# A change to a kernel

A Trainium2 kernel in raw Bass. Each change is traced through the code before it is run; then its result is given, and at the end why.

## The inputs

From the reference program:

~~~python
kernel_name = 'mk_decoder_postln_d1_seqx_r4_689a29'
~~~

The reference program's inputs, by name, type and shape:

~~~text
x: float32 [8, 256, 512]
fside_S2_0: float32 [256]
ctx_2048: float32 [8, 256, 512]
L0_attn_q1_w: float32 [512, 512]
L0_attn_k1_w: float32 [512, 512]
L0_attn_q2_w: float32 [512, 512]
L0_attn_k2_w: float32 [512, 512]
L0_attn_v_w: float32 [512, 512]
L0_attn_o_w: float32 [512, 512]
L0_attn_lambda_param: float32 [16]
L0_xattn_k: float32 [32, 512]
L0_ffn_w1: float32 [1365, 512]
L0_ffn_w3: float32 [1365, 512]
L0_ffn_w2: float32 [512, 1365]
~~~

## The kernel

This version passes the check below. Parts that the changes do not touch are left out, as marked.

~~~python
from contextlib import ExitStack
import numpy as np
import concourse.bass as bass
from concourse import mybir
F32 = mybir.dt.float32
F16 = mybir.dt.float16
I32 = mybir.dt.int32
ALU = mybir.AluOpType
ACT = mybir.ActivationFunctionType
AX = mybir.AxisListType.X
RMAX = bass.bass_isa.ReduceOp.max
RADD = bass.bass_isa.ReduceOp.add
ds = bass.ds
P = 128
B, S, D = 8, 256, 512
H, HD = 16, 32
KC = D // P
SB = S // P
PER_BLK = P // HD
NBLK = H // PER_BLK
FILTERS, CH = 32, 8
CUT = 2
NEAR = (KC - CUT) * P
# ... lines 24 to 33 left out
def wait(eng, sem, value):
    if not (isinstance(value, int) and value <= 0):
        eng.wait_ge(sem, value)
def wait_alone(eng, sem, value, passed):
    if not (isinstance(value, int) and value <= 0):
        eng.wait_ge(sem, value)
        if not isinstance(value, int):
            eng.sem_inc(passed, 1)
class Chain:
    def __init__(self, eng, sem, base=0, passed=None):
        self.eng, self.sem, self.base, self.passed, self.n = eng, sem, base, passed, 0
    def then(self, ins):
        self.n += 1
        ins.then_inc(self.sem, 1)
        wait_alone(self.eng, self.sem, self.base + self.n, self.passed)
RSQRT_STEPS = 1 + 1 + 3 * 4
def rsqrt(chain, eng, out, var, tmp):
    safe, square = (x[:] for x in tmp)
    chain.then(eng.tensor_scalar(safe, var, EPS, None, ALU.add))
    chain.then(eng.tensor_scalar(out.bitcast(I32), safe.bitcast(I32), -0.5, RSQRT_SEED, ALU.mult, ALU.add))
    for _ in range(3):
        chain.then(eng.tensor_tensor(square, out, out, ALU.mult))
        chain.then(eng.tensor_tensor(square, square, safe, ALU.mult))
        chain.then(eng.tensor_scalar(square, square, -0.5, 1.5, ALU.mult, ALU.add))
        chain.then(eng.tensor_tensor(out, out, square, ALU.mult))
def prepare(nc, t, d):
    with ExitStack() as ctx:
        sb = lambda name, shape, dt: ctx.enter_context(nc.sbuf_tensor(name, shape, dt))
        sem = lambda name: ctx.enter_context(nc.semaphore(name))
# ... lines 63 to 67 left out
        lam = sb("lam", [P, H], F32)
# ... lines 69 to 80 left out
        block = ctx.enter_context(nc.Block())
        @block.sync
        def _(sp):
            sp.dma_start(filt[:], d["filt"]).then_inc(filt_loaded, 16)
            sp.dma_start(lam[:], d["lam"].rearrange("(o h) -> o h", o=1).broadcast_to([P, H])).then_inc(lam_loaded, 16)
# ... lines 86 to 95 left out
        def _(pool):
            pool.memset(t["ident"][:], 0.0).then_inc(ident_zero, 1)
            pool.wait_ge(ident_zero, 1)
            pool.affine_select(out=t["ident"][:], in_=t["ident"][:], compare_op=ALU.not_equal, fill=1.0, base=0,
# ... lines 100 to 104 left out
        def _(act):
# ... lines 106 to 108 left out
            for i in range(6):
                act.activation(t["w_hi"][:, i, :], w_stage[:, i, :], ACT.Copy, scale=t["scale"][:, CQ1 + i:CQ1 + i + 1]).then_inc(w_hi_ready, 1)
        @block.vector
        def _(dve):
# ... lines 113 to 115 left out
            ch.then(dve.tensor_reduce(part_max[0:FILTERS, CK:CK + 1], filt[:], AX, ALU.max, apply_absolute_value=True))
            dve.wait_ge(lam_loaded, 16)
            ch.then(dve.tensor_reduce(part_max[:, CLAM:CLAM + 1], lam[:], AX, ALU.max, apply_absolute_value=True))
            ch.then(dve.tensor_scalar(part_max[:, CLAM:CLAM + 1], part_max[:, CLAM:CLAM + 1], 1.0, None, ALU.add))
            for i in range(6):
                dve.wait_ge(w_loaded[i], 16)
                ch.then(dve.tensor_reduce(part_max[:, CQ1 + i:CQ1 + i + 1], w_stage[:, i, :], AX, ALU.max, apply_absolute_value=True))
            dve.wait_ge(x_loaded, 16)
            dve.tensor_reduce(part_max[:, CX:CX + 1], x_stage[:], AX, ALU.max, apply_absolute_value=True).then_inc(max_ready, 1)
# ... lines 125 to 127 left out
            ch.then(dve.reciprocal(t["scale"][:], pow2[:]))
# ... lines 129 to 131 left out
            ch.then(dve.reciprocal(t["unscale"][:], t["scale"][:]))
# ... lines 133 to 135 left out
            ch.then(dve.tensor_tensor(tmp[:, 3:4], un[:, CQ2:CQ2 + 1], un[:, CK2:CK2 + 1], ALU.mult))
            ch.then(dve.tensor_scalar(t["score_scale"][:], tmp[:, 2:4], tmp[:, 0:1], float(HD) ** -0.5, ALU.mult, ALU.mult))
            ch.then(dve.tensor_tensor(tmp[:, 1:2], un[:, CX:CX + 1], un[:, CLAM:CLAM + 1], ALU.mult))
            ch.then(dve.tensor_tensor(tmp[:, 2:3], un[:, CV:CV + 1], un[:, CO:CO + 1], ALU.mult))
            ch.then(dve.tensor_tensor(t["attn_unscale"][:], tmp[:, 1:2], tmp[:, 2:3], ALU.mult))
            ch.then(dve.memset(t["mix_factor"][:, :, 0], 1.0))
            ch.then(dve.tensor_scalar(t["mix_factor"][:, :, 0], t["mix_factor"][:, :, 0], t["scale"][:, CLAM:CLAM + 1], None, ALU.mult))
            ch.then(dve.tensor_scalar(t["mix_factor"][:, :, 1], lam[:], t["scale"][:, CLAM:CLAM + 1], -1.0, ALU.mult, ALU.mult))
            ch.then(dve.tensor_scalar(t["neg_score_scale"][:], t["score_scale"][:], -1.0, None, ALU.mult))
            dve.nop().then_inc(scaled, 1)
            dve.wait_ge(filt_hi_ready, 1)
            dve.scalar_tensor_tensor(out=filt_halves[:, 1, :], in0=filt[:], scalar=t["scale"][0:FILTERS, CK:CK + 1],
                                     in1=filt_halves[:, 0, :], op0=ALU.mult, op1=ALU.subtract).then_inc(filt_lo_ready, 1)
            for i in range(6):
# ... lines 150 to 174 stand in the diff
        sem = lambda name: ctx.enter_context(nc.semaphore(name))
        w_hi, w_lo, ident = t["w_hi"], t["w_lo"], t["ident"]
        w4 = lambda w, i: w[:, i, :].rearrange("p (c n) -> p c n", c=KC)
        xT = sb("xT", [P, 2, KC * S], F32)
        x_hi = sb("x_hi", [P, 2, KC * S], F16)
        x_lo = sb("x_lo", [P, 2, KC * S], F16)
        qk = sb("qk", [P, 2, 2, 2, 2, S], F16)
        stack = sb("stack", [3 * HD, 2, NBLK, PER_BLK, 2, S], F16)
# ... lines 183 to 192 stand in the diff
        o_hi = sb("o_hi", [P, NBLK, S], F16)
        o_lo = sb("o_lo", [P, NBLK, S], F16)
        x_rows = sb("x_rows", [P, SB, D], F32)
        resid = sb("resid", [P, SB, D], F32)
        stats = sb("stats", [P, SB, 6], F32)
        moments = sb("moments", [P, SB, 2], F32)
        rstd = sb("rstd", [P, SB], F32)
        nt = [sb(f"newton{k}", [P, SB], F32) for k in range(2)]
        y1 = sb("y1", [P, 2, SB, D], F32)
        w_chunk = sb("w_chunk", [P, 3, CHUNK], F32)
# ... lines 203 to 209 stand in the diff
        qk_done, qk_hi, qk_lo, stacked = sem("qk_done"), sem("qk_hi"), sem("qk_lo"), sem("stacked")
        v_done, v_ready = sem("v_done"), sem("v_ready")
        scores_done, max_done, bias_ready, exp_done = sem("scores_done"), sem("max_done"), sem("bias_ready"), sem("exp_done")
        inv_done, coef_ready, scaled2_ready, mix_done = sem("inv_done"), sem("coef_ready"), sem("scaled2_ready"), sem("mix_done")
        tr_done, mixedT_ready, pv_done, o_hi_ready, o_lo_ready = (
            sem("tr_done"), sem("mixedT_ready"), sem("pv_done"), sem("o_hi_ready"), sem("o_lo_ready"))
        proj_done, resid_done, stats_done, moments_done = sem("proj_done"), sem("resid_done"), sem("stats_done"), sem("moments_done")
        rstd_chain, y1_ready, yT_done, yT_ready = sem("rstd_chain"), sem("y1_ready"), sem("yT_done"), sem("yT_ready")
        passed = sem("passed_attention")
        block = ctx.enter_context(nc.Block())
        PREPARE, FIRST, FULL, LAST, DRAIN = (
            dict(project=p, attend=a, close=c) for p, a, c in
            ((True, False, False), (True, True, False), (True, True, True), (False, True, True), (False, False, True)))
        def steps(eng, step):
# ... lines 224 to 228 left out
            step(B - 1, 1, LAST, FULL)
            step(B, 0, DRAIN, LAST)
        def lagging(b, par, slot, lag, now):
            if slot >= lag:
                return (b, slot - lag, par) if now["attend"] else None
            return (b - 1, slot - lag + H, 1 - par) if now["close"] else None
        @block.sync
        def _(sp):
            def step(b, par, now, before):
                n, m = b + 1, b - 1
                if now["project"]:
                    if before is None:
                        sp.dma_start(xT[:, 0, :], d["xT"][:, 0:KC * S]).then_inc(xT_loaded, 16)
                    wait_alone(sp, x_hi_ready, n, passed)
# ... lines 243 to 249 stand in the diff
                        wait_alone(sp, resid_done, b * SB, passed)
                        sp.dma_start(x_rows[:].rearrange("p (o s) n -> p o s n", o=1),
                                     d["x"][ds(b, 1)].rearrange("o (s p) n -> p o s n", p=P)).then_inc(rows_loaded, 16)
                    if now["close"] and blk == 3:
                        wait_alone(sp, y1_ready, (m + 1) * SB, passed)
                        sp.dma_start(d["y1_rows"][ds(m, 1)].rearrange("o (s p) n -> p o s n", p=P),
# ... lines 256 to 262 stand in the diff
                        for j in range(PER_BLK):
                            for row, halves in enumerate(((0, 0), (0, 1), (1, 0))):
                                for which, half in enumerate(halves):
                                    sp.dma_start(stack[HD * row:HD * row + HD, which, blk, j, :, :],
                                                 qk[HD * j:HD * j + HD, blk % 2, half, which, :, :]).then_inc(stacked, 16)
# ... lines 268 to 285 stand in the diff
                    pe.wait_ge(x_lo_ready, n + 1)
                for slot in range(H):
                    if now["attend"]:
                        blk, j = slot // PER_BLK, slot % PER_BLK
                        if j == 0:
                            pe.wait_ge(stacked, (b * NBLK + blk + 1) * COPIES * 16)
                        wait(pe, exp_done, b * H + slot - 1)
                        for w in range(2):
                            for s in range(SB):
# ... lines 295 to 308 stand in the diff
                        wait(pe, mixedT_ready, q * H + h)
                        for kb in range(SB):
                            for s in range(SB):
                                ins = pe.matmul(ps_t[:, kb, s * P:s * P + P], mixed[:, h % 2, s, kb * P:kb * P + P], ident[:],
                                                start=True, stop=True, is_transpose=True, skip_group_check=True)
                        ins.then_inc(tr_done, 1)
                    if (at := lagging(b, par, slot, PV_LAG, now)) is not None:
                        q, h, qp = at
                        blk, j = h // PER_BLK, h % PER_BLK
                        if h == 0:
                            pe.wait_ge(v_ready, (q + 1) * SB)
                        if j == 0:
                            wait(pe, o_lo_ready, q * NBLK + blk)
                        pe.wait_ge(mixedT_ready, q * H + h + 1)
                        for kb in range(SB):
                            ins = pe.matmul(ps_o[HD * j:HD * j + HD, 0:S], v[:, qp, kb, h * HD:h * HD + HD], mixedT[:, h % 2, kb, :],
# ... lines 325 to 357 stand in the diff
            def load_scale(name, at):
                reg = act.alloc_register(name)
                act.reg_load(reg, at.bitcast(I32))
                return reg
            x_scale = load_scale("x_scale", t["scale"][0:1, CX:CX + 1])
            score_scale = [load_scale(f"score_scale{w}", t["score_scale"][0:1, w:w + 1]) for w in range(2)]
            def split_x(n, par):
                act.wait_ge(xT_loaded, (n + 1) * 16)
                wait(act, v_done, (n - 1) * SB)
                act.activation(x_hi[:, par, :], xT[:, par, :], ACT.Copy, scale=x_scale).then_inc(x_hi_ready, 1)
            def toeplitz(part):
                which, at = part % 3, part // 3 * TOEP_FILTERS
                if which < 2:
                    src, width, dst = d["filt_halves"], D, d["toeplitz"][at:at + TOEP_FILTERS, which]
                else:
                    src, width, dst = d["filt_whole"], NEAR, d["toeplitz_near"][at:at + TOEP_FILTERS]
                src = bass.AP(tensor=src.tensor, offset=(which % 2 * FILTERS + at) * (width + P) + P,
                              ap=[[width + P, TOEP_FILTERS], [-1, P], [1, width]])
                act.dma_start(dst, src).then_inc(t["toep_written"], 16)
            def step(b, par, now, before):
                n, m = b + 1, b - 1
                if before is None:
                    split_x(0, 0)
                for slot in range(H):
                    if before == PREPARE and slot < TOEP_PARTS:
# ... lines 383 to 401 stand in the diff
                        act.copy(mixedT[:, h % 2, :, :], ps_t[:]).then_inc(mixedT_ready, 1)
                    if (at := lagging(b, par, slot, PV_LAG, now)) is not None and at[1] % PER_BLK == PER_BLK - 1:
                        q, h, _ = at
                        blk = h // PER_BLK
                        act.wait_ge(pv_done, q * NBLK + blk + 1)
                        act.copy(o_hi[:, blk, :], ps_o[:, 0:S]).then_inc(o_hi_ready, 1)
                    if now["project"] and slot in V_SLOTS:
# ... lines 409 to 421 stand in the diff
        @block.gpsimd
        def _(pool):
# ... lines 424 to 436 stand in the diff
        @block.vector
        def _(dve):
            def split_x(n, par):
                dve.wait_ge(x_hi_ready, n + 1)
                wait(dve, v_done, (n - 1) * SB)
                dve.scalar_tensor_tensor(out=x_lo[:, par, :], in0=xT[:, par, :], scalar=t["scale"][:, CX:CX + 1],
                                         in1=x_hi[:, par, :], op0=ALU.mult, op1=ALU.subtract).then_inc(x_lo_ready, 1)
            def step(b, par, now, before):
                n, m = b + 1, b - 1
                if before is None:
                    split_x(0, 0)
                for slot in range(H):
                    if now["attend"]:
                        dve.wait_ge(scores_done, b * H + slot + 1)
                        if isinstance(b, int) and b * H + slot >= 2 or not isinstance(b, int):
# ... lines 452 to 517 stand in the diff
FW = WCOLS // FILTERS
GROUPS = KC * B
def convolution(nc, t, d):
    with ExitStack() as ctx:
        sb = lambda name, shape, dt: ctx.enter_context(nc.sbuf_tensor(name, shape, dt))
        sem = lambda name: ctx.enter_context(nc.semaphore(name))
        ctx_T = sb("ctx_T", [P, GROUPS, S], F32)
        skip = sb("skip", [P, S], F32)
        toep = sb("toep", [P, 2, 2, D], F16)
        toep_near = sb("toep_near", [P, 2, NEAR], F32)
        prod = sb("prod", [P, 2, GROUPS, CH, CH], F32)
        prod_hi = sb("prod_hi", [P, 2, CUT * B, CH, CH], F16)
        prod_lo = sb("prod_lo", [P, 2, CUT * B, CH, CH], F16)
        gated = sb("gated", [P, 2, GROUPS, CH, CH], F32)
        half_sum = sb("half_sum", [P, 2, GROUPS, CH // 2, CH], F32)
# ... lines 533 to 545 left out
        ps = ctx.enter_context(nc.psum_tensor("ps_conv", [P, 2, KC, 512], F32))
# ... lines 547 to 554 left out
        passed = sem("passed_convolution")
        block = ctx.enter_context(nc.Block())
# ... lines 557 to 559 left out
        def _(sp):
            for c in range(KC):
                sp.dma_start(ctx_T[:, c * B:c * B + B, :], d["ctxT"][:, c * B:c * B + B, :]).then_inc(ctx_loaded[c], 16)
            sp.dma_start(skip[:], d["skip"].rearrange("(o n) -> o n", o=1).broadcast_to([P, S])).then_inc(skip_loaded, 16)
            def load(h, par):
                wait_alone(sp, conv_done, (h - 1) * 2, passed)
                wait_alone(sp, toep_loaded, h * 32, passed)
                sp.dma_start(toep[:, par, :, :].unsqueeze(1), d["toeplitz"][ds(h, 1)].rearrange("o a p n -> p o a n")).then_inc(toep_loaded, 16)
                sp.dma_start(toep_near[:, par, :].unsqueeze(1), d["toeplitz_near"][ds(h, 1)].rearrange("o p n -> p o n")).then_inc(toep_loaded, 16)
                wait_alone(sp, ternary_done, (h - 1) * 3, passed)
                wait_alone(sp, part_loaded, h * 16, passed)
                sp.dma_start(w_part[:, par], d["wffn"][:, :, ds(h * FW, FW)]).then_inc(part_loaded, 16)
# ... lines 572 to 574 left out
        def _(pe):
            def conv(h, par):
                wait(pe, gated_done, (h - 1) * 2)
# ... lines 578 to 581 left out
                for k in range(2):
# ... lines 583 to 588 left out
                    for n, (lb, w, products, mb) in enumerate(terms):
                        if k == 0 and products is prod_lo:
                            pe.wait_ge(lo_ready, h + 1)
                        ins = pe.matmul(ps[:, par, lb, :], w, products[:, par, mb * B:mb * B + B].rearrange("p b i j -> p (b i j)"),
                                        start=all(x[0] != lb for x in terms[:n]), stop=all(x[0] != lb for x in terms[n + 1:]),
                                        skip_group_check=True)
                    ins.then_inc(conv_done, 1)
            filters(pe, conv)
        of_filter = lambda tile, h: tile[:, :, ds(h * CH, CH)]
        cut, whole = slice(0, CUT * B), slice(CUT * B, GROUPS)
        @block.scalar
        def _(act):
            def split(h, par):
                act.wait_ge(cut_ready, h + 1)
                wait(act, conv_done, (h - 1) * 2)
                act.copy(prod_hi[:, par], prod[:, par, cut]).then_inc(hi_ready, 1)
            filters(act, split)
        @block.gpsimd
        def _(pool):
# ... lines 608 to 612 left out
            def low(h, par):
                wait_alone(pool, hi_ready, h + 1, passed)
                wait_alone(pool, conv_done, (h - 1) * 2, passed)
                pool.tensor_tensor(prod_lo[:, par], prod[:, par, cut], prod_hi[:, par], ALU.subtract).then_inc(lo_ready, 1)
            def halve(h, par):
                wait_alone(pool, gated_done, h * 2 + 2, passed)
                wait_alone(pool, summed_done, h - 1, passed)
                pool.tensor_tensor(half_sum[:, par], gated[:, par, :, 0:CH // 2], gated[:, par, :, CH // 2:CH], ALU.add).then_inc(half_done, 1)
            def skip_rows(h, par):
# ... lines 622 to 625 left out
                pool.tensor_tensor(vxs[:, par], vx[:], skip[:, ds(h * CH, CH)].unsqueeze(1).broadcast_to([P, GROUPS, CH]),
                                   ALU.mult).then_inc(vxs_done, 1)
            def step(h, par):
# ... lines 629 to 636 left out
                pool.tensor_tensor(skip_term[:, par], of_filter(ctx_T, h), u[:, par].unsqueeze(2).broadcast_to([P, GROUPS, CH]),
# ... lines 638 to 643 left out
        def _(dve):
            ch = Chain(dve, conv_chain)
            for c in range(KC):
                dve.wait_ge(ctx_loaded[c], 16)
                ch.then(dve.tensor_reduce(cmax[:, c:c + 1], ctx_T[:, c * B:c * B + B, :].rearrange("p b s -> p (b s)"), AX, ALU.max,
                                          apply_absolute_value=True))
            dve.tensor_reduce(cmax[:, KC:KC + 1], cmax[:, 0:KC], AX, ALU.max).then_inc(cmax_ready, 1)
            dve.tensor_reduce(wsum[:], t["w_sums"][:].rearrange("p b k -> p k b"), AX, ALU.add).then_inc(wsum_ready, 1)
# ... lines 652 to 654 left out
            ch.then(dve.reciprocal(tmp[:, 1:2], tmp[:, 0:1]))
            ch.then(dve.tensor_scalar(tmp[:, 1:2], tmp[:, 1:2], 512.0, None, ALU.mult))
            for c in range(KC):
                ins = dve.tensor_scalar(ctx_T[:, c * B:c * B + B, :], ctx_T[:, c * B:c * B + B, :], tmp[:, 1:2], None, ALU.mult)
                ch.then(ins)
# ... lines 660 to 670 left out
            def product(h, par, groups, ready):
                n = groups.stop - groups.start
                at = (slice(None), groups, ds(h * CH, CH))
                dve.tensor_tensor(prod[:, par, groups], y1T[at].unsqueeze(3).broadcast_to([P, n, CH, CH]),
                                  ctx_T[at].unsqueeze(2).broadcast_to([P, n, CH, CH]), ALU.mult).then_inc(ready, 1)
            def product_cut(h, par):
                wait(dve, lo_ready, h - 1)
                product(h, par, cut, cut_ready)
            def product_whole(h, par):
                wait(dve, conv_done, (h - 1) * 2)
                product(h, par, whole, whole_ready)
            def row_sum(h, par):
                dve.wait_ge(half_done, h + 1)
                wait(dve, out_done, h)
                dve.tensor_reduce(summed[:], half_sum[:, par].rearrange("p g i j -> p g j i"), AX, ALU.add).then_inc(summed_done, 1)
            def add_skip(h, par):
                dve.wait_ge(summed_done, h + 1)
                dve.wait_ge(skip_done, h + 1)
                dve.tensor_tensor(of_filter(conv_T, h), summed[:], skip_term[:, par], ALU.add).then_inc(out_done, 1)
            def skip_sum(h, par):
                dve.wait_ge(vxs_done, h + 1)
                wait(dve, skip_done, h - 1)
                dve.tensor_reduce(u[:, par], vxs[:, par], AX, ALU.add).then_inc(u_done, 1)
            def step(h, par):
                static = isinstance(h, int)
                wait(dve, half_done, h - 1)
                half = GROUPS // 2
                for k in range(2):
                    dve.wait_ge(conv_done, h * 2 + k + 1)
                    dve.tensor_tensor(gated[:, par, k * half:(k + 1) * half], ps[:, par, 2 * k:2 * k + 2, :].rearrange("p c (b i j) -> p (c b) i j", b=B, i=CH),
                                      ctx_T[:, k * half:(k + 1) * half, ds(h * CH, CH)].unsqueeze(3).broadcast_to([P, half, CH, CH]),
# ... lines 702 to 711 left out
                for k in range(3):
                    dve.wait_ge(below_done, h * 3 + k + 1)
                    dve.scalar_tensor_tensor(out=t["ternary"][:, k, ds(h * FW, FW)], in0=w_part[:, par, k, :], scalar=limit[:, 0, k:k + 1],
                                             in1=below[:, k, :], op0=ALU.is_gt, op1=ALU.subtract).then_inc(ternary_done, 1)
# ... lines 716 to 737 left out
def feed_forward(nc, t, d):
    with ExitStack() as ctx:
        sb = lambda name, shape, dt: ctx.enter_context(nc.sbuf_tensor(name, shape, dt))
        sem = lambda name: ctx.enter_context(nc.semaphore(name))
        ident = t["ident"]
        conv_b = sb("conv_b", [P, 2, KC, S], F32)
        y1 = sb("y1_back", [P, 2, SB, D], F32)
        resid = sb("resid2", [P, SB, D], F32)
        resid3 = sb("resid3", [P, SB, D], F32)
        stats = sb("stats2", [P, 2, SB, 6], F32)
        moments = sb("moments2", [P, 2, SB, 2], F32)
        rstd = sb("rstd2", [P, 2, SB], F32)
# ... lines 750 to 760 left out
        ps_f = ctx.enter_context(nc.psum_tensor("ps_f", [P, 2, 512], F32))
        ps_h = ctx.enter_context(nc.psum_tensor("ps_h", [P, 4, 2, S], F32))
        ps_y = ctx.enter_context(nc.psum_tensor("ps_y", [P, SB, D], F32))
        conv_loaded, y1_loaded, stored = sem("conv_loaded"), sem("y1_loaded"), sem("stored")
        scal_chain, scal_ready = sem("scal_chain"), sem("scal_ready")
        back_done, resid_done, stats_done, moments_done = sem("back_done"), sem("resid2_done"), sem("stats2_done"), sem("moments2_done")
# ... lines 767 to 772 left out
        passed = sem("passed_feed_forward")
# ... lines 774 to 787 left out
        def _(sp):
# ... lines 789 to 793 left out
            def step(b, par, front, main):
                if front:
                    n = b + 1
                    wait_alone(sp, back_done, (n - 1) * SB, passed)
                    wait_alone(sp, resid_done, (n - 1) * SB, passed)
                    wait_alone(sp, conv_loaded, n * 16, passed)
                    sp.dma_start(conv_b[:, 1 - par].unsqueeze(2), conv_T[:, :, ds(n, 1), :]).then_inc(conv_loaded, 16)
                    wait_alone(sp, y1_loaded, n * 16, passed)
                    sp.dma_start(y1[:, 1 - par].rearrange("p (o s) n -> p o s n", o=1),
                                 d["y1_rows"][ds(n, 1)].rearrange("o (s p) n -> p o s n", p=P)).then_inc(y1_loaded, 16)
# ... lines 804 to 808 left out
        def _(pe):
            def back(n, par):
                pe.wait_ge(conv_loaded, (n + 1) * 16)
                for s in range(SB):
                    wait(pe, y2_lo_ready, n * 2)
                    for c in range(KC):
                        ins = pe.matmul(ps_f[:, s, c * P:c * P + P], conv_b[:, par, c, s * P:s * P + P], ident[:],
                                        start=True, stop=True, is_transpose=True, skip_group_check=True)
                    ins.then_inc(back_done, 1)
            def y2_transposes(n, par):
                pe.wait_ge(y2_ready, (n + 1) * SB)
                for k in range(2):
                    for c in range(2):
                        for s in range(SB):
                            ins = pe.matmul(ps_f[:, k, c * S + s * P:c * S + s * P + P], y2[:, par, s, (2 * k + c) * P:(2 * k + c + 1) * P],
                                            ident[:], start=True, stop=True, is_transpose=True, skip_group_check=True)
                    ins.then_inc(y2T_done, 1)
            def hidden(b, par, c):
                wait(pe, g_ready, b * HC + c - 3)
                for k in range(2):
                    for kc in range(KC):
                        for half, x in enumerate((y2_hi, y2_lo)):
                            ins = pe.matmul(ps_h[:, c % 4, k, :], w13[:, k, kc, c * P:c * P + P], x[:, par, kc, :],
                                            start=(kc == 0 and half == 0), stop=(kc == KC - 1 and half == 1), skip_group_check=True)
                ins.then_inc(h_done, 1)
            def down(b, par, c):
                pe.wait_ge(g_lo_ready, b * HC + c + 1)
                if c == 0:
                    wait(pe, resid3_done, b * SB)
                for s in range(SB):
                    for half, x in enumerate((g_hi, g_lo)):
                        ins = pe.matmul(ps_y[:, s, :], x[:, c % 4, s * P:s * P + P], w2[:, c, :],
# ... lines 841 to 860 left out
        def _(act):
# ... lines 862 to 889 left out
        def _(pool):
# ... lines 891 to 907 left out
        def _(dve):
# ... lines 909 to 998 left out
def kernel(x, fside_S2_0, ctx_2048, L0_attn_q1_w, L0_attn_k1_w, L0_attn_q2_w, L0_attn_k2_w, L0_attn_v_w, L0_attn_o_w,
# ... lines 1000 to 1021 left out
    d["filt_halves"] = nc.dram_tensor("filt_halves_dram", (2, FILTERS, D + P), F16, kind="Internal").ap()
    d["filt_whole"] = nc.dram_tensor("filt_whole_dram", (FILTERS, NEAR + P), F32, kind="Internal").ap()
    d["toeplitz_near"] = nc.dram_tensor("toeplitz_near", (FILTERS, P, NEAR), F32, kind="Internal").ap()
    d["toeplitz"] = nc.dram_tensor("toeplitz", (FILTERS, 2, P, D), F16, kind="Internal").ap()
# ... lines 1026 to 1028 left out
~~~

## The check

Each version is built for the chip and then run in the instruction-level simulator with its race detector on. The run must end, and the outputs must be finite and agree with the reference within bounds. A version can fail by a data race, a semaphore race, a deadlock, NaN or inf, wrong values, a read of memory that it has not written, or a refusal by the build. The simulator fills memory that was never written with NaN and refuses most reads of bytes that still belong to an earlier tile. The race detector takes semaphore waits and drains, with what follows from them, as order. Queue order serves between TensorE's matmuls and transposes, except in the row-tile case below; on another engine it does not order a compute instruction's write after an earlier compute instruction's read, whatever the distance. It also counts as data races, when nothing orders them, two engines on one PSUM bank and 32-partition quadrant, reads included; two matmuls from different row tiles of one tiling mode into one bank and quadrant; and two Pool instructions in which different Q7 cores both read or both write the same 16 partitions, the cores being counted from each operand's start partition. A wait on an engine's compute instruction covers its earlier compute instructions. Most reads of SBUF or PSUM bytes last written under another tensor's name are refused, padding included.

## Change 1, to the kernel above

~~~diff
--- before.py
+++ after.py
@@ -150,25 +150,16 @@
                 dve.wait_ge(w_hi_ready, i + 1)
                 dve.scalar_tensor_tensor(out=t["w_lo"][:, i, :], in0=w_stage[:, i, :], scalar=t["scale"][:, CQ1 + i:CQ1 + i + 1],
                                          in1=t["w_hi"][:, i, :], op0=ALU.mult, op1=ALU.subtract).then_inc(w_lo_ready, 1)
-MIX_LAG, TR_LAG, PV_LAG, O_LO_LAG = 1, 2, 3, 4
-QK_LO_LAG = 1
-V_SLOTS, O_SLOTS, YT_SLOTS = (12, 14), (4, 5), (11, 13)
+COEF_LAG, MIX_LAG, TR_LAG, PV_LAG, O_LO_LAG = 1, 2, 3, 4, 5
+O_SLOTS, RESID_SLOTS, STATS_SLOTS, Y1_SLOTS, YT_SLOTS = (5, 7), (6, 8), (7, 9), (11, 12), (13, 15)
+V_SLOTS = (9, 11)
+SUM_SLOTS = (3, 5, 13)
+SPLIT_SLOT = 14
 CHUNK = WCOLS // B
 TOEP_FILTERS = 8
 TOEP_PARTS = 3 * FILTERS // TOEP_FILTERS
+PAIRS = 2 * NBLK
 COPIES = PER_BLK * 6
-def general_uses(project, close):
-    uses, n = [], 0
-    for slot in range(H):
-        here = [("qk", slot)]
-        here += [(kind, slots.index(slot)) for kind, slots in (("v", V_SLOTS), ("o", O_SLOTS), ("yT", YT_SLOTS)) if slot in slots]
-        for kind, k in here:
-            if (project if kind in ("qk", "v") else close):
-                uses.append((slot, kind, k, n % 2))
-            n += 1
-    assert n % 2 == 0
-    return uses
-BANK = {(kind, k): bank for _, kind, k, bank in general_uses(True, True)}
 def attention(nc, t, d):
     with ExitStack() as ctx:
         sb = lambda name, shape, dt: ctx.enter_context(nc.sbuf_tensor(name, shape, dt))
@@ -183,10 +174,10 @@
         v = sb("v", [P, 2, SB, D], F32)
         row_max = sb("row_max", [P, 2, 2, SB], F32)
         neg_bias = sb("neg_bias", [P, 2, 2, SB], F32)
-        probs = sb("probs", [P, 2, 2, SB, S], F32)
-        sums = sb("sums", [P, 2, 2, SB], F32)
-        inv = sb("inv", [P, 2, 2, SB], F32)
-        coef = sb("coef", [P, 2, 2, SB], F32)
+        probs = sb("probs", [P, 4, 2, SB, S], F32)
+        sums = sb("sums", [P, 4, 2, SB], F32)
+        inv = sb("inv", [P, 4, 2, SB], F32)
+        coef = sb("coef", [P, 4, 2, SB], F32)
         scaled2 = sb("scaled2", [P, 2, SB, S], F32)
         mixed = sb("mixed", [P, 2, SB, S], F32)
         mixedT = sb("mixedT", [P, 2, SB, S], F32)
@@ -203,7 +194,8 @@
         ps_s = ctx.enter_context(nc.psum_tensor("ps_s", [P, 4, SB, S], F32))
         ps_t = ctx.enter_context(nc.psum_tensor("ps_t", [P, SB, S], F32))
         ps_o = ctx.enter_context(nc.psum_tensor("ps_o", [P, 512], F32))
-        ps_g = ctx.enter_context(nc.psum_tensor("ps_g", [P, 2, 512], F32))
+        ps_p = ctx.enter_context(nc.psum_tensor("ps_p", [P, 2, S], F32))
+        ps_g = ctx.enter_context(nc.psum_tensor("ps_g", [P, 512], F32))
         xT_loaded, rows_loaded, chunk_loaded, y1_stored = sem("xT_loaded"), sem("rows_loaded"), sem("chunk_loaded"), sem("y1_stored")
         chunk_summed = sem("chunk_summed")
         x_hi_ready, x_lo_ready = sem("x_hi_ready"), sem("x_lo_ready")
@@ -243,7 +235,7 @@
                     wait_alone(sp, x_lo_ready, n, passed)
                     wait_alone(sp, xT_loaded, 16 * (n + 1), passed)
                     sp.dma_start(xT[:, par, :], d["xT"][:, ds((n + 1) * (KC * S), KC * S)]).then_inc(xT_loaded, 16)
-                    wait_alone(sp, chunk_summed, n, passed)
+                    wait_alone(sp, chunk_summed, n * 3, passed)
                     sp.dma_start(w_chunk[:], d["wffn"][:, :, ds(n * CHUNK, CHUNK)]).then_inc(chunk_loaded, 16)
                 for blk in range(NBLK):
                     if now["attend"] and blk == 2:
@@ -256,7 +248,7 @@
                                      y1[:, 1 - par, :, :].rearrange("p (o s) n -> p o s n", o=1)).then_inc(y1_stored, 16)
                         wait_alone(sp, y1_stored, 16 * (m + 1), passed)
                     if now["project"]:
-                        wait_alone(sp, qk_lo, n * H + 4 * blk + 4, passed)
+                        wait_alone(sp, qk_lo, n * PAIRS + 2 * blk + 2, passed)
                         if now["attend"]:
                             wait_alone(sp, scores_done, b * H + 4 * blk + 4, passed)
                         wait_alone(sp, stacked, (n * NBLK + blk) * COPIES * 16, passed)
@@ -268,18 +260,19 @@
             steps(sp, step)
         @block.tensor
         def _(pe):
-            def freed(b, now, before, kind, k):
-                uses = general_uses(now["project"], now["close"])
-                at = next(i for i, (_, kd, kk, _) in enumerate(uses) if (kd, kk) == (kind, k))
-                bank = BANK[kind, k]
-                earlier = [(u, 0) for u in uses[:at] if u[3] == bank]
-                if not earlier and before is not None:
-                    earlier = [(u, 1) for u in general_uses(before["project"], before["close"]) if u[3] == bank]
-                if earlier:
-                    (_, kd, kk, _), back = earlier[-1]
-                    s, per, batch = {"qk": (qk_lo, H, 1), "v": (v_ready, SB, 1), "o": (resid_done, SB, -1), "yT": (yT_ready, 2, -1)}[kd]
-                    wait(pe, s, (b + (batch - back)) * per + kk + 1)
-                return bank
+            def freed(b, now, kind, k):
+                n, m = b + 1, b - 1
+                if k == 1:
+                    s, value = {"o": (resid_done, m * SB + 1), "v": (v_ready, n * SB + 1), "yT": (yT_ready, m * 2 + 1)}[kind]
+                elif kind == "o":
+                    s, value = yT_ready, m * 2
+                elif kind == "v" and now["close"]:
+                    s, value = resid_done, (m + 1) * SB
+                elif now["project"]:
+                    s, value = v_ready, (n + (kind == "yT")) * SB
+                else:
+                    s, value = resid_done, (m + 1) * SB
+                wait(pe, s, value)
             def step(b, par, now, before):
                 n, m = b + 1, b - 1
                 if now["project"]:
@@ -295,14 +288,42 @@
                                 ins = pe.matmul(ps_s[:, 2 * (slot % 2) + w, s, :], stack[:, 0, blk, j, w, s * P:s * P + P],
                                                 stack[:, 1, blk, j, w, :], start=True, stop=True)
                         ins.then_inc(scores_done, 1)
-                    if now["project"]:
-                        blk, which = slot // 4, slot % 4
-                        bank = freed(b, now, before, "qk", slot)
+                    if now["project"] and slot % 2 == 0:
+                        blk, w_at = slot // 4, slot % 4
+                        wait(pe, qk_lo, n * PAIRS + slot // 2)
+                        for i in range(2):
+                            for c in range(KC):
+                                for k, (w, x) in enumerate(((w_hi, x_hi), (w_hi, x_lo), (w_lo, x_hi))):
+                                    ins = pe.matmul(ps_p[:, i, :], w4(w, w_at + i)[:, c, blk * P:blk * P + P],
+                                                    x[:, 1 - par, c * S:c * S + S], start=(c == 0 and k == 0), stop=(c == KC - 1 and k == 2))
+                        ins.then_inc(qk_done, 1)
+                    if now["project"] and slot in V_SLOTS:
+                        s = V_SLOTS.index(slot)
+                        freed(b, now, "v", s)
                         for c in range(KC):
-                            for k, (w, x) in enumerate(((w_hi, x_hi), (w_hi, x_lo), (w_lo, x_hi))):
-                                ins = pe.matmul(ps_g[:, bank, 0:S], w4(w, which)[:, c, blk * P:blk * P + P],
-                                                x[:, 1 - par, c * S:c * S + S], start=(c == 0 and k == 0), stop=(c == KC - 1 and k == 2))
-                        ins.then_inc(qk_done, 1)
+                            for k, (x, w) in enumerate(((x_hi, w_hi), (x_lo, w_hi), (x_hi, w_lo))):
+                                ins = pe.matmul(ps_g[:], x[:, 1 - par, c * S + s * P:c * S + s * P + P], w4(w, 4)[:, c, :],
+                                                start=(c == 0 and k == 0), stop=(c == KC - 1 and k == 2))
+                        ins.then_inc(v_done, 1)
+                    if now["close"] and slot in O_SLOTS:
+                        s = O_SLOTS.index(slot)
+                        pe.wait_ge(o_lo_ready, (m + 1) * NBLK)
+                        freed(b, now, "o", s)
+                        for c in range(KC):
+                            for k, (o, w) in enumerate(((o_hi, w_hi), (o_lo, w_hi), (o_hi, w_lo))):
+                                ins = pe.matmul(ps_g[:], o[:, c, s * P:s * P + P], w4(w, 5)[:, c, :],
+                                                start=(c == 0 and k == 0), stop=(c == KC - 1 and k == 2))
+                        ins.then_inc(proj_done, 1)
+                    if now["close"] and slot in YT_SLOTS:
+                        k = YT_SLOTS.index(slot)
+                        pe.wait_ge(y1_ready, (m + 1) * SB)
+                        freed(b, now, "yT", k)
+                        for c in range(2):
+                            for s in range(SB):
+                                ins = pe.matmul(ps_g[:, c * S + s * P:c * S + s * P + P],
+                                                y1[:, 1 - par, s, (2 * k + c) * P:(2 * k + c + 1) * P], ident[:],
+                                                start=True, stop=True, is_transpose=True, skip_group_check=True)
+                        ins.then_inc(yT_done, 1)
                     if (at := lagging(b, par, slot, TR_LAG, now)) is not None:
                         q, h, _ = at
                         pe.wait_ge(mix_done, q * H + h + 1)
@@ -325,33 +346,6 @@
                                             start=(kb == 0), stop=(kb == SB - 1), skip_group_check=True)
                         if j == PER_BLK - 1:
                             ins.then_inc(pv_done, 1)
-                    if now["project"] and slot in V_SLOTS:
-                        s = V_SLOTS.index(slot)
-                        bank = freed(b, now, before, "v", s)
-                        for c in range(KC):
-                            for k, (x, w) in enumerate(((x_hi, w_hi), (x_lo, w_hi), (x_hi, w_lo))):
-                                ins = pe.matmul(ps_g[:, bank, :], x[:, 1 - par, c * S + s * P:c * S + s * P + P], w4(w, 4)[:, c, :],
-                                                start=(c == 0 and k == 0), stop=(c == KC - 1 and k == 2))
-                        ins.then_inc(v_done, 1)
-                    if now["close"] and slot in O_SLOTS:
-                        s = O_SLOTS.index(slot)
-                        pe.wait_ge(o_lo_ready, (m + 1) * NBLK)
-                        bank = freed(b, now, before, "o", s)
-                        for c in range(KC):
-                            for k, (o, w) in enumerate(((o_hi, w_hi), (o_lo, w_hi), (o_hi, w_lo))):
-                                ins = pe.matmul(ps_g[:, bank, :], o[:, c, s * P:s * P + P], w4(w, 5)[:, c, :],
-                                                start=(c == 0 and k == 0), stop=(c == KC - 1 and k == 2))
-                        ins.then_inc(proj_done, 1)
-                    if now["close"] and slot in YT_SLOTS:
-                        k = YT_SLOTS.index(slot)
-                        pe.wait_ge(y1_ready, (m + 1) * SB)
-                        bank = freed(b, now, before, "yT", k)
-                        for c in range(2):
-                            for s in range(SB):
-                                ins = pe.matmul(ps_g[:, bank, c * S + s * P:c * S + s * P + P],
-                                                y1[:, 1 - par, s, (2 * k + c) * P:(2 * k + c + 1) * P], ident[:],
-                                                start=True, stop=True, is_transpose=True, skip_group_check=True)
-                        ins.then_inc(yT_done, 1)
             steps(pe, step)
         @block.scalar
         def _(act):
@@ -383,19 +377,19 @@
                         toeplitz(slot)
                     if now["attend"]:
                         act.wait_ge(bias_ready, b * H + slot + 1)
-                        wait(act, mix_done, b * H + slot - 1)
+                        wait(act, mix_done, b * H + slot - 3)
                         for w in range(2):
                             for s in range(SB):
-                                ins = act.activation(probs[:, slot % 2, w, s, :], ps_s[:, 2 * (slot % 2) + w, s, :], ACT.Exp,
+                                ins = act.activation(probs[:, slot % 4, w, s, :], ps_s[:, 2 * (slot % 2) + w, s, :], ACT.Exp,
                                                      bias=neg_bias[:, slot % 2, w, s:s + 1], scale=score_scale[w],
-                                                     accum_out=sums[:, slot % 2, w, s:s + 1])
+                                                     accum_out=sums[:, slot % 4, w, s:s + 1])
                         ins.then_inc(exp_done, 1)
-                    if now["project"]:
-                        blk, which = slot // 4, slot % 4
-                        act.wait_ge(qk_done, n * H + slot + 1)
-                        if which == 0:
+                    if now["project"] and slot % 2 == 0:
+                        blk, w = slot // 4, slot // 2 % 2
+                        act.wait_ge(qk_done, n * PAIRS + slot // 2 + 1)
+                        if w == 0:
                             wait(act, stacked, (n * NBLK + blk - 1) * COPIES * 16)
-                        act.copy(qk[:, blk % 2, 0, which % 2, which // 2, :], ps_g[:, BANK["qk", slot], 0:S]).then_inc(qk_hi, 1)
+                        act.copy(qk[:, blk % 2, 0, :, w, :], ps_p[:]).then_inc(qk_hi, 1)
                     if (at := lagging(b, par, slot, TR_LAG, now)) is not None:
                         q, h, _ = at
                         act.wait_ge(tr_done, q * H + h + 1)
@@ -409,13 +403,13 @@
                         s = V_SLOTS.index(slot)
                         act.wait_ge(v_done, n * SB + s + 1)
                         wait(act, pv_done, (n - 1) * NBLK)
-                        act.copy(v[:, 1 - par, s, :], ps_g[:, BANK["v", s], :]).then_inc(v_ready, 1)
+                        act.copy(v[:, 1 - par, s, :], ps_g[:]).then_inc(v_ready, 1)
                     if now["close"] and slot in YT_SLOTS:
                         k = YT_SLOTS.index(slot)
                         act.wait_ge(yT_done, m * 2 + k + 1)
                         act.copy(t["y1T"][:, 2 * k:2 * k + 2, ds(m, 1), :],
-                                 ps_g[:, BANK["yT", k], :].rearrange("p (c o s) -> p c o s", c=2, o=1)).then_inc(yT_ready, 1)
-                    if now["project"] and slot == H - 2:
+                                 ps_g[:].rearrange("p (c o s) -> p c o s", c=2, o=1)).then_inc(yT_ready, 1)
+                    if now["project"] and slot == SPLIT_SLOT:
                         split_x(n + 1, par)
             steps(act, step)
             act.wait_ge(yT_ready, 2 * B)
@@ -424,13 +418,13 @@
             def step(b, par, now, before):
                 m = b - 1
                 for slot in range(H):
-                    if (at := lagging(b, par, slot, MIX_LAG, now)) is not None:
+                    if (at := lagging(b, par, slot, COEF_LAG, now)) is not None:
                         q, h, _ = at
                         wait_alone(pool, coef_ready, q * H + h + 1, passed)
                         wait_alone(pool, mix_done, q * H + h - 1, passed)
-                        pool.tensor_tensor(scaled2[:, h % 2], probs[:, h % 2, 1], coef[:, h % 2, 1].unsqueeze(2).broadcast_to([P, SB, S]),
+                        pool.tensor_tensor(scaled2[:, h % 2], probs[:, h % 4, 1], coef[:, h % 4, 1].unsqueeze(2).broadcast_to([P, SB, S]),
                                            ALU.mult).then_inc(scaled2_ready, 1)
-                    if now["close"] and slot == 7:
+                    if now["close"] and slot == STATS_SLOTS[-1]:
                         wait_alone(pool, moments_done, (m + 1) * SB, passed)
                         rsqrt(Chain(pool, rstd_chain, m * RSQRT_STEPS, passed), pool, rstd[:], moments[:, :, 1], nt)
             steps(pool, step)
@@ -452,66 +446,68 @@
                             dve.wait_ge(exp_done, b * H + slot - 1)
                         hp = slot % 2
                         dve.tensor_reduce(row_max[:, hp], ps_s[:, 2 * hp:2 * hp + 2], AX, ALU.max).then_inc(max_done, 1)
+                    coefs = lagging(b, par, slot, COEF_LAG, now)
+                    if coefs is not None:
+                        q, h, _ = coefs
+                        dve.wait_ge(exp_done, q * H + h + 1)
+                        dve.reciprocal(inv[:, h % 4], sums[:, h % 4]).then_inc(inv_done, 1)
+                    if now["attend"]:
                         dve.wait_ge(max_done, b * H + slot + 1)
                         dve.tensor_tensor(neg_bias[:, hp], row_max[:, hp], t["neg_score_scale"][:].unsqueeze(2).broadcast_to([P, 2, SB]),
                                           ALU.mult).then_inc(bias_ready, 1)
-                    mix = lagging(b, par, slot, MIX_LAG, now)
-                    if mix is not None:
-                        q, h, _ = mix
-                        hp = h % 2
-                        dve.wait_ge(exp_done, q * H + h + 1)
-                        dve.reciprocal(inv[:, hp], sums[:, hp]).then_inc(inv_done, 1)
+                    if coefs is not None:
+                        q, h, _ = coefs
                         dve.wait_ge(inv_done, q * H + h + 1)
-                        dve.tensor_tensor(coef[:, hp], inv[:, hp], t["mix_factor"][:, h, :].unsqueeze(2).broadcast_to([P, 2, SB]),
+                        dve.tensor_tensor(coef[:, h % 4], inv[:, h % 4], t["mix_factor"][:, h, :].unsqueeze(2).broadcast_to([P, 2, SB]),
                                           ALU.mult).then_inc(coef_ready, 1)
-                    at = (n, slot - QK_LO_LAG) if slot >= QK_LO_LAG and now["project"] else (
-                        (b, slot - QK_LO_LAG + H) if slot < QK_LO_LAG and before is not None and before["project"] else None)
-                    if at is not None:
-                        q, k = at
-                        blk, which = k // 4, k % 4
-                        dve.wait_ge(qk_hi, q * H + k + 1)
-                        dst = qk[:, blk % 2, :, which % 2, which // 2, :]
-                        dve.tensor_tensor(dst[:, 1, :], ps_g[:, BANK["qk", k], 0:S], dst[:, 0, :], ALU.subtract).then_inc(qk_lo, 1)
+                    if now["project"] and slot % 2 == 1:
+                        blk, w = slot // 4, slot // 2 % 2
+                        dve.wait_ge(qk_hi, n * PAIRS + slot // 2 + 1)
+                        dve.tensor_tensor(qk[:, blk % 2, 1, :, w, :], ps_p[:], qk[:, blk % 2, 0, :, w, :], ALU.subtract).then_inc(qk_lo, 1)
+                    if (at := lagging(b, par, slot, MIX_LAG, now)) is not None:
+                        q, h, _ = at
+                        dve.wait_ge(scaled2_ready, q * H + h + 1)
+                        wait(dve, tr_done, q * H + h - 1)
+                        for s in range(SB):
+                            ins = dve.scalar_tensor_tensor(out=mixed[:, h % 2, s, :], in0=probs[:, h % 4, 0, s, :], scalar=coef[:, h % 4, 0, s:s + 1],
+                                                           in1=scaled2[:, h % 2, s, :], op0=ALU.mult, op1=ALU.add)
+                        ins.then_inc(mix_done, 1)
                     if (at := lagging(b, par, slot, O_LO_LAG, now)) is not None and at[1] % PER_BLK == PER_BLK - 1:
                         q, h, _ = at
                         blk = h // PER_BLK
                         dve.wait_ge(o_hi_ready, q * NBLK + blk + 1)
                         dve.tensor_tensor(o_lo[:, blk, :], ps_o[:, 0:S], o_hi[:, blk, :], ALU.subtract).then_inc(o_lo_ready, 1)
-                    if mix is not None:
-                        q, h, _ = mix
-                        hp = h % 2
-                        dve.wait_ge(scaled2_ready, q * H + h + 1)
-                        wait(dve, tr_done, q * H + h - 1)
-                        for s in range(SB):
-                            ins = dve.scalar_tensor_tensor(out=mixed[:, hp, s, :], in0=probs[:, hp, 0, s, :], scalar=coef[:, hp, 0, s:s + 1],
-                                                           in1=scaled2[:, hp, s, :], op0=ALU.mult, op1=ALU.add)
-                        ins.then_inc(mix_done, 1)
-                    if now["close"] and slot - 1 in O_SLOTS:
-                        s = O_SLOTS.index(slot - 1)
+                    if now["close"] and slot in STATS_SLOTS:
+                        s = STATS_SLOTS.index(slot)
+                        dve.wait_ge(resid_done, m * SB + s + 1)
+                        dve.bn_stats(stats[:, s, :], resid[:, s, :]).then_inc(stats_done, 1)
+                    if now["close"] and slot in RESID_SLOTS:
+                        s = RESID_SLOTS.index(slot)
                         dve.wait_ge(proj_done, m * SB + s + 1)
                         if s == 0:
                             dve.wait_ge(rows_loaded, (m + 1) * 16)
                             if isinstance(b, int):
                                 wait(dve, y1_ready, m * SB)
-                        dve.scalar_tensor_tensor(out=resid[:, s, :], in0=ps_g[:, BANK["o", s], :], scalar=t["attn_unscale"][:, 0:1],
+                        dve.scalar_tensor_tensor(out=resid[:, s, :], in0=ps_g[:], scalar=t["attn_unscale"][:, 0:1],
                                                  in1=x_rows[:, s, :], op0=ALU.mult, op1=ALU.add).then_inc(resid_done, 1)
-                        dve.wait_ge(resid_done, m * SB + s + 1)
-                        dve.bn_stats(stats[:, s, :], resid[:, s, :]).then_inc(stats_done, 1)
+                    if now["project"] and slot in SUM_SLOTS:
+                        k = SUM_SLOTS.index(slot)
+                        dve.wait_ge(chunk_loaded, (n + 1) * 16)
+                        dve.tensor_reduce(t["w_sums"][:, ds(n, 1), k:k + 1], w_chunk[:, k:k + 1, :].unsqueeze(1), AX, ALU.add,
+                                          apply_absolute_value=True).then_inc(chunk_summed, 1)
+                    if now["close"] and slot in STATS_SLOTS:
+                        s = STATS_SLOTS.index(slot)
                         wait_alone(dve, stats_done, m * SB + s + 1, passed)
                         dve.bn_aggr(moments[:, s, :], stats[:, s, :]).then_inc(moments_done, 1)
-                    if now["project"] and slot == 7:
-                        dve.wait_ge(chunk_loaded, (n + 1) * 16)
-                        dve.tensor_reduce(t["w_sums"][:, ds(n, 1), :], w_chunk[:].unsqueeze(1), AX, ALU.add,
-                                          apply_absolute_value=True).then_inc(chunk_summed, 1)
-                    if now["close"] and slot == 9:
+                    if now["close"] and slot in Y1_SLOTS:
+                        s = Y1_SLOTS.index(slot)
                         dve.wait_ge(rstd_chain, (m + 1) * RSQRT_STEPS)
                         if isinstance(b, int):
                             wait(dve, yT_done, (m - 1) * 2)
                             wait(dve, y1_stored, (m - 1) * 16)
-                        for s in range(SB):
-                            dve.tensor_scalar(y1[:, 1 - par, s, :], resid[:, s, :], moments[:, s, 0:1], rstd[:, s:s + 1],
-                                              ALU.subtract, ALU.mult).then_inc(y1_ready, 1)
-                    if now["project"] and slot == H - 1:
+                        dve.tensor_scalar(y1[:, 1 - par, s, :], resid[:, s, :], moments[:, s, 0:1], rstd[:, s:s + 1],
+                                          ALU.subtract, ALU.mult).then_inc(y1_ready, 1)
+                    if now["project"] and slot == SPLIT_SLOT:
                         split_x(n + 1, par)
             steps(dve, step)
             dve.wait_ge(y1_ready, B * SB)
~~~

### Trace

1. The hunks, in diff order.
- Constants: lags become COEF 1, MIX 2, TR 3, PV 4, O_LO 5. There are new slot tables, and `PAIRS` = 8. `general_uses` and `BANK` go.
- SBUF: `probs`, `sums`, `inv`, `coef` go from 2 to 4 buffers.
- PSUM: `ps_g` shrinks to one bank, and `ps_p` [P,2,S] is new.
- SP: `chunk_summed` is counted in threes, `qk_lo` in pairs.
- PE: `freed` is rewritten. q/k projections run in pairs on even slots. v, o and yT move ahead of the mix transposes and PV.
- ACT: exp uses `slot % 4`. One copy serves a q/k pair. Copies read `ps_g[:]`. `split_x` sits at slot 14.
- Pool: `COEF_LAG`, and rsqrt at slot 9.
- DVE: reciprocal, coef, qk_lo, mix, stats, resid, sums and y1 are reordered.

2. Space. PSUM: `ps_s` is 4×2×256×4 = 8 KiB, so four banks; `ps_t`, `ps_o`, `ps_p`, `ps_g` take one each. That makes eight, exactly what the Trainium skill's PSUM page gives. In SBUF, `probs` grows from 8 to 16 KiB per partition. The printed attention buffers are about 112 KiB, and `w_hi`, `w_lo`, `y1T`, `ident` about 80 KiB if all are live. `WCOLS` and other allocations are in left-out lines, so the total cannot be formed. This remains a residual risk.

3. q/k layout and `ps_p`. At slot 6, `w_at` = 2, so i = 0,1 uses weights 2,3 (q2,k2). ACT writes `qk[:, blk % 2, 0, :, w, :]` with w = 6//2%2 = 1. The old index was `which % 2, which // 2` = (0,1),(1,1), so the layout agrees. The i=1 group starts after i=0 has stopped; its start clears bits, not data, so i=0 survives.

4. `ps_p` handoff. PE slot 0 waits `qk_lo` ≥ 8n, slot 2 waits 8n+1, slot 14 waits 8n+7. DVE raises pair 0 at slot 1 and pair 7 at slot 15. ACT reads after `qk_done`, DVE after `qk_hi`, PE rewrites after `qk_lo`: one engine on the bank at a time. SP waits 8n+2blk+2, which for blk 3 is 8n+8, the whole batch. Overwriting `qk[blk % 2]` is held by the unchanged `stacked` wait when `w == 0`; DVE inherits it through `qk_hi`. Closed.

5. `ps_g`, one bank. A FULL step runs o0(5), o1(7), v0(9), v1(11), yT0(13), yT1(15).
- o0 waits `yT_ready` ≥ 2m, o1 waits `resid_done` ≥ 2m+1.
- v0 waits `resid_done` ≥ 2m+2, v1 waits `v_ready` ≥ 2n+1.
- yT0 waits `v_ready` ≥ 2n+2, yT1 waits `yT_ready` ≥ 2m+1.

Each names the reader of the preceding use. In LAST and DRAIN, yT0 takes the `resid_done` branch, which is right without v. In PREPARE and FIRST, v0 waits `v_ready` ≥ 2n.

6. Does the first closing step have a hole? At b=1, m=0, o0 waits `yT_ready` ≥ 0, which is nothing, yet the last user is v1 of step 0, read by ACT at slot 11. Before `freed` stands `pe.wait_ge(o_lo_ready, (m + 1) * NBLK)`. That DVE o_lo waited on the ACT `o_hi` copy of batch 0's block 3, at step 1 slot 3, later in ACT's queue than the v1 copy. A wait on an engine's compute instruction covers its earlier compute instructions, so the order holds.

7. `o_hi` reuse. ACT writes block 0 of batch b at slot 7 (h=3, lag 4), while o1 of batch b-1 reads columns 128 to 255 of every block of `o_hi` at PE slot 7. Can the write overtake? ACT waits `pv_done`, raised by PV in slot 7, and the o block now stands before PV in PE order. The skill's TensorE page says matmuls complete in program order. o1 is covered, and `o_lo` follows through `o_hi_ready`.

8. Four-deep buffers. ACT slot 5 writes `probs[1]`, last used by head 1, and waits `mix_done` ≥ 16b+2, so heads 0 and 1 are mixed. Mix had waited `scaled2_ready`, so the Pool read is also done. `sums[1]` was read by the reciprocal before that mix. A rewrite of `inv[h % 4]` waits `exp_done` of h, which followed mix h-4 and hence coef h-4. The `coef` write waits `inv_done`, after mix h-4 in the DVE queue; Pool's read was covered earlier. `scaled2`, `mixed` and `mixedT` remain two deep: Pool waits `mix_done` h-1, DVE waits `tr_done` h-1. `tr_done` for h covers PV h-2, since TR h is in slot h+3 and PV h-2 in slot h+2.

9. `split_x` at slot 14 writes `x_hi[:, par]`, last read by batch n-1. Its `v_done` wait no longer comes after the q/k matmuls, since v1 is slot 11 and a pair runs at 14. ACT itself waited that pair's `qk_done` in step b-1 slot 14, so the reads are finished. DVE's `x_lo` inherits this from `x_hi_ready`. The bias for slot 15 comes after the DVE split, but ACT's split precedes its slot-15 exp, so no cycle.

10. Layer norm and chunk. resid 6,8; stats 7,9; y1 11,12. bn_stats waits `resid_done` 2m+1 and 2m+2, raised a slot earlier. Pool rsqrt at slot 9 waits `moments_done` 2m+2, issued in DVE slot 9; y1 waits `rstd_chain`. The next resid write is held by `proj_done`, because PE waited `y1_ready` in the previous step. The three sums raise `chunk_summed` to 3(n+1), and the next load waits 3n for its own n. Output [P,1,1] matches input [P,1,1,CHUNK].

11. Deadlock over a middle trip. PE slot 8 needs `qk_lo` from DVE slot 7, which needs exp 6, mix 5 and `tr_done` through head 3 (PE slot 6): earlier. PV head 4 at slot 8 needs o_lo block 0, DVE slot 8, which needs `o_hi` from ACT slot 7 and mix 6 with `tr_done` through head 4 (PE slot 7). PE 9 needs resid at DVE 8, which needs PE 7; PE 13 needs y1 at DVE 12. Pool slot 10 needs coef 9 and mix 7, after its rsqrt. SP's slowest wait in blk 2, `resid_done`, feeds nothing required in the same step. All edges point backward. DRAIN takes heads 11 to 15 through the lagging branches, with `neg_bias` guarded by `attend`.

12. Weighing. No printed access is left unordered and no count is off. The riskiest new access is the single `ps_g` bank at the first o0, closed by `pe.wait_ge(o_lo_ready, (m + 1) * NBLK)`; next is `o_hi` at slot 7, closed by `pv_done` after o1. What remains open is the SBUF total with its left-out sizes. The forecast is a pass.

Verdict before the run: it passes the check (chance of passing: 84 in 100).

### Result

The version passed the check.

## Why change 1 passed

A near version failed with a data race:

~~~text
RaceCondition: Single-core race (core 0)
WRITE(o_hi) without proper synchronization with prior op READ(o_hi) which is PE instruction #763, but this WRITE is only synchronized with PE instructions through #760.
Prior Instruction I-1796 :  PE Matmult out=[dt.float32@ps_g_set:[[512, 128], [1, 512]]] in=[dt.float16@w_lo_set+10240:[[12288, 128], [1, 512]], dt.float16@o_hi_set+128:[[1024, 128], [1, 128]]] start_tensor_calc=False stop_tensor_calc=False tile_size=(128, 128) tile_position=(0, 0) 
Current Instruction I-3376 : ACT TensorCopy wait:S[pv_done]>=R[Activation_tmp_3373] out=[dt.float16@o_hi_set:[[1024, 128], [1, 256]]] in=[dt.float32@ps_o_set:[[512, 128], [1, 256]]]  update:S[o_hi_ready]++1
~~~

From that version to this one:

~~~diff
--- before.py
+++ after.py
@@ -298,26 +298,4 @@
                                                     x[:, 1 - par, c * S:c * S + S], start=(c == 0 and k == 0), stop=(c == KC - 1 and k == 2))
                         ins.then_inc(qk_done, 1)
-                    if (at := lagging(b, par, slot, TR_LAG, now)) is not None:
-                        q, h, _ = at
-                        pe.wait_ge(mix_done, q * H + h + 1)
-                        wait(pe, mixedT_ready, q * H + h)
-                        for kb in range(SB):
-                            for s in range(SB):
-                                ins = pe.matmul(ps_t[:, kb, s * P:s * P + P], mixed[:, h % 2, s, kb * P:kb * P + P], ident[:],
-                                                start=True, stop=True, is_transpose=True, skip_group_check=True)
-                        ins.then_inc(tr_done, 1)
-                    if (at := lagging(b, par, slot, PV_LAG, now)) is not None:
-                        q, h, qp = at
-                        blk, j = h // PER_BLK, h % PER_BLK
-                        if h == 0:
-                            pe.wait_ge(v_ready, (q + 1) * SB)
-                        if j == 0:
-                            wait(pe, o_lo_ready, q * NBLK + blk)
-                        pe.wait_ge(mixedT_ready, q * H + h + 1)
-                        for kb in range(SB):
-                            ins = pe.matmul(ps_o[HD * j:HD * j + HD, 0:S], v[:, qp, kb, h * HD:h * HD + HD], mixedT[:, h % 2, kb, :],
-                                            start=(kb == 0), stop=(kb == SB - 1), skip_group_check=True)
-                        if j == PER_BLK - 1:
-                            ins.then_inc(pv_done, 1)
                     if now["project"] and slot in V_SLOTS:
                         s = V_SLOTS.index(slot)
@@ -347,4 +325,26 @@
                                                 start=True, stop=True, is_transpose=True, skip_group_check=True)
                         ins.then_inc(yT_done, 1)
+                    if (at := lagging(b, par, slot, TR_LAG, now)) is not None:
+                        q, h, _ = at
+                        pe.wait_ge(mix_done, q * H + h + 1)
+                        wait(pe, mixedT_ready, q * H + h)
+                        for kb in range(SB):
+                            for s in range(SB):
+                                ins = pe.matmul(ps_t[:, kb, s * P:s * P + P], mixed[:, h % 2, s, kb * P:kb * P + P], ident[:],
+                                                start=True, stop=True, is_transpose=True, skip_group_check=True)
+                        ins.then_inc(tr_done, 1)
+                    if (at := lagging(b, par, slot, PV_LAG, now)) is not None:
+                        q, h, qp = at
+                        blk, j = h // PER_BLK, h % PER_BLK
+                        if h == 0:
+                            pe.wait_ge(v_ready, (q + 1) * SB)
+                        if j == 0:
+                            wait(pe, o_lo_ready, q * NBLK + blk)
+                        pe.wait_ge(mixedT_ready, q * H + h + 1)
+                        for kb in range(SB):
+                            ins = pe.matmul(ps_o[HD * j:HD * j + HD, 0:S], v[:, qp, kb, h * HD:h * HD + HD], mixedT[:, h % 2, kb, :],
+                                            start=(kb == 0), stop=(kb == SB - 1), skip_group_check=True)
+                        if j == PER_BLK - 1:
+                            ins.then_inc(pv_done, 1)
             steps(pe, step)
         @block.scalar
~~~

The place most easily broken is `o_hi`. In slot 7 PE runs the second output projection for batch b-1 (`O_SLOTS` is `(5, 7)`) and the value matmuls for head 3 of batch b (`PV_LAG` is 4). ACT then overwrites block 0 of `o_hi` after `act.wait_ge(pv_done, q * NBLK + blk + 1)`. That wait protects the projection's reads only if they precede the `pv_done` matmul in PE's order. The check's rule, that a wait on an engine's compute instruction covers its earlier compute instructions, decides it; the TensorE page's in-order matmul completion agrees.

In the near version the transpose and value blocks stood before the projection. Its message names the pair: PE instruction #763, a Matmult reading `o_hi_set+128` with `w_lo_set+10240`, against an ACT TensorCopy waiting on `pv_done` and ordered only through #760. The offsets fit the c = 0, s = 1, `(o_hi, w_lo)` term. Moving those blocks below the projections puts every such read ahead of the increment; `o_lo` is then covered through `o_hi_ready`.

The single `ps_g` bank is held by `freed`, and at the first `o0` by `pe.wait_ge(o_lo_ready, (m + 1) * NBLK)`. Its DVE source waited on an ACT `o_hi` copy issued after the last `v` copy.

The trace in hindsight. The forecast was right. Step 7 decided it, naming the `o_hi` overwrite and its PE order.

Step 9 is false in "no longer comes after the q/k matmuls": the old `V_SLOTS` ended at 14 while a q/k projection ran in slot 15, so `v_done` did not cover them all before either.

Step 11 is false in "mix 5 and tr_done through head 3" for the slot-7 `qk_lo`: that subtraction precedes mix 5 in DVE's slot 7. The preceding mix is head 4, which waits for transposes through head 2. It is also false in calling `resid_done` SP's slowest wait in blk 2: that is raised at DVE slot 8, while the `qk_lo` and `scores_done` waits after it need slot 11. The edges still point backward.

Step 2 left the SBUF total open because of left-out sizes; the pass settles that it fits. The pass also settles the deadlock and `ps_g` doubts for the simulator; a chip run is not run.

To carry over. When blocks on one engine's queue are reordered or lags change, check for each semaphore that guards a buffer whether its increment still comes after every read it must cover. Here `pv_done` had to follow the last projection reading `o_hi`.
